# A change to a kernel

A Trainium2 kernel in Tile for eight cores. Each change is traced through the code before it is run; then its result is given, and at the end why.

## The inputs

From the reference program:

~~~python
kernel_name = 'mk_prb_d1_jaxref_r8_58ccf2'
~~~

The reference program's inputs, by name, type and shape, before any split over the cores:

~~~text
L0_attn_x: bfloat16 [2, 1024, 256]
L0_attn_W_q: bfloat16 [256, 256]
L0_attn_W_k: bfloat16 [256, 64]
L0_attn_W_v: bfloat16 [256, 64]
L0_attn_W_o: bfloat16 [256, 256]
L0_ffn_Wr: bfloat16 [256, 8]
L0_ffn_Wg: bfloat16 [8, 256, 256]
L0_ffn_Wu: bfloat16 [8, 256, 256]
L0_ffn_Wd: bfloat16 [8, 256, 256]
~~~

## The kernel

This version passes the check below.

~~~python
import math
import ml_dtypes
import numpy as np
import concourse.bass as bass
from concourse import mybir
BF = mybir.dt.bfloat16
F32 = mybir.dt.float32
ACT = mybir.ActivationFunctionType
ALU = mybir.AluOpType
AX = mybir.AxisListType
S = 1024
D = 256
NH = 16
NKV = 4
HD = 16
NE = 8
LIMIT = 7.0
EPS = 1e-5
DEN_LO = 1e-25
DEN_HI = 1e30
def input_shard_spec():
    return {"L0_attn_x": ("core_a", None, None)}
def rope_tables():
    pos = np.arange(S, dtype=np.float64)
    half = HD // 2
    freq = 1.0 / 10000.0 ** (np.arange(half) / half)
    ang = pos[None, :] * freq[:, None]
    c = np.repeat(np.cos(ang), 2, axis=0)
    s = np.repeat(np.sin(ang), 2, axis=0)
    csk = np.tile(np.concatenate([c, s], 0), (4, 1))
    cos = np.tile(c, (8, 1))
    sin = np.tile(s, (8, 1))
    csk2 = np.concatenate([csk, csk], 1).astype(ml_dtypes.bfloat16)
    cs = np.stack([cos, sin], 1).astype(ml_dtypes.bfloat16)
    return csk2, cs
def kernel(tc, ins, outs):
    nc = tc.nc
    x_d = ins["L0_attn_x"]
    out_d = outs[0]
    csk_np, cs_np = rope_tables()
    csk_d = nc.inline_tensor(csk_np, name="rope_k")
    cs_d = nc.inline_tensor(cs_np, name="rope_q")
    id_d = nc.inline_tensor(np.eye(128).astype(ml_dtypes.bfloat16), name="ident128")
    from contextlib import ExitStack
    with ExitStack() as st:
        const = st.enter_context(tc.sbuf_pool(name="const", bufs=1))
        work = st.enter_context(tc.sbuf_pool(name="work", bufs=4))
        epool = st.enter_context(tc.sbuf_pool(name="epool", bufs=14))
        ps = st.enter_context(tc.psum_pool(name="ps", bufs=1))
        count = [0]
        def bank(b, shape, dt=F32):
            count[0] += 1
            return ps.tile(shape, dt, offset=2048 * b, name="ps%d" % count[0])
        x_sb = const.tile([128, 8, D], BF, name="x_sb")
        cs = const.tile([128, 2, 256], BF, name="cs")
        csk = const.tile([128, S], BF, name="csk")
        pid = nc.sync.partition_id()
        off = nc.sync.snap((pid % 4) * 256)
        def load_x(b, o):
            nc.sync.dma_start(out=x_sb[:, 2 * b:2 * b + 2, :], in_=x_d[0, bass.ds(o, 256), :].rearrange("(t p) d -> p t d", p=128))
        load_x(0, off)
        offs = [off] + [nc.sync.snap(((pid + b) % 4) * 256) for b in range(1, 4)]
        for b in range(1, 4):
            load_x(b, offs[b])
        nc.sync.dma_start(out=cs[:], in_=cs_d[:, :, bass.ds(off, 256)])
        nc.sync.dma_start(out=csk[:], in_=csk_d[:, bass.ds(off, S)])
        wq = const.tile([128, 2, D], BF, name="wq")
        wk = const.tile([128, 2, 64], BF, name="wk")
        wv = const.tile([128, 2, 64], BF, name="wv")
        wr = const.tile([128, 2, NE], BF, name="wr")
        wo = const.tile([128, 2, D], BF, name="wo")
        ident = const.tile([128, 128], BF, name="ident")
        kp = "(k p) n -> p k n"
        eps_t = const.tile([128, 1], F32, name="eps_t")
        junk = const.tile([128, 1], F32, name="junk")
        nc.vector.memset(eps_t[:], EPS)
        nc.scalar.activation(junk[:], eps_t[:], ACT.Exp)
        nc.scalar.dma_start(out=wq[:], in_=ins["L0_attn_W_q"].rearrange(kp, p=128))
        nc.scalar.dma_start(out=ident[:], in_=id_d[:, :])
        nc.scalar.dma_start(out=wk[:], in_=ins["L0_attn_W_k"].rearrange(kp, p=128))
        nc.scalar.dma_start(out=wv[:], in_=ins["L0_attn_W_v"].rearrange(kp, p=128))
        nc.sync.dma_start(out=wr[:], in_=ins["L0_ffn_Wr"].rearrange(kp, p=128))
        wg = const.tile([128, NE, 2, D], BF, name="wg")
        wu = const.tile([128, NE, 2, D], BF, name="wu")
        wd = const.tile([128, NE, 2, D], BF, name="wd")
        ek = "e (k p) n -> p e k n"
        for e0 in range(0, NE, 2):
            for w, nm in ((wg, "L0_ffn_Wg"), (wu, "L0_ffn_Wu"), (wd, "L0_ffn_Wd")):
                nc.sync.dma_start(out=w[:, e0:e0 + 2], in_=ins[nm][e0:e0 + 2].rearrange(ek, p=128))
        nc.sync.dma_start(out=wo[:], in_=ins["L0_attn_W_o"].rearrange(kp, p=128))
        mhalf = const.tile([128, 1], F32, name="mhalf")
        ones = const.tile([128, 512], BF, name="ones")
        vaug = const.tile([128, 8, NKV, HD + 1], BF, name="vaug")
        wqa = const.tile([128, 2, NH, 2, HD], BF, name="wqa")
        wqb = const.tile([128, 2, NH, 2, HD], BF, name="wqb")
        wkx = const.tile([128, 2, NKV, 2, HD], BF, name="wkx")
        stats = const.tile([128, 8, 6], F32, name="stats")
        mv = const.tile([128, 8, 2], F32, name="mv")
        rstd = const.tile([128, 8], F32, name="rstd")
        kscale = const.tile([128, 2], F32, name="kscale")
        nmr = const.tile([128, 2], F32, name="nmr")
        xn = const.tile([128, 2, D], BF, name="xn")
        xnT = const.tile([128, 2, 256], BF, name="xnT")
        xT = const.tile([128, 2, S], BF, name="xT")
        csr = const.tile([128, 2, 256], BF, name="csr")
        wqc = const.tile([128, 2, D], BF, name="wqc")
        xs = const.tile([128, 6, D], BF, name="xs")
        wvc = const.tile([128, 2, 64], BF, name="wvc")
        kk = const.tile([128, S], BF, name="kk")
        qq = const.tile([128, 4, 256], BF, name="qq")
        lg = const.tile([128, 2, NE], F32, name="lg")
        wgt = const.tile([128, 2, NE], BF, name="wgt")
        wbc = const.tile([128, NE, 256], BF, name="wbc")
        act_t = const.tile([128, 2, NE, 2, 128], BF, name="act_t")
        fin = [const.tile([128, D + 2 * h], BF, name="fin%d" % h) for h in range(2)]
        every = [const.tile([128, 8, D + 2 * h], BF, name="every%d" % h) for h in range(2)]
        okays = const.tile([128, 2, NH], F32, name="okays")
        attn = const.tile([128, 2, NH, HD], BF, name="attn")
        avg = const.tile([128, 128], BF, name="avg")
        ones_f = const.tile([128, 128], F32, name="ones_f")
        def prep_consts():
            nc.gpsimd.memset(ones[:], 1.0)
            nc.gpsimd.memset(mhalf[:], -0.5)
            nc.gpsimd.memset(avg[:], 1.0 / D)
            nc.gpsimd.memset(ones_f[:], 1.0)
            nc.gpsimd.memset(vaug[:, :, :, HD:HD + 1], 1.0)
        def center_weights(b):
            cm = bank(b, [128, 384])
            def means(w, c0, n):
                for k in range(2):
                    nc.tensor.matmul(cm[:, c0:c0 + n], avg[:], w[:, k, :], start=(k == 0), stop=(k == 1))
            def center_q():
                means(wq, 0, D)
                nc.vector.tensor_tensor(wqc[:], wq[:], cm[:, 0:D].unsqueeze(1).to_broadcast([128, 2, D]), ALU.subtract)
            def center_k():
                means(wk, D, 64)
                out = wkx[:].rearrange("p k h u (i two) -> p k h u i two", two=2)
                w_p = wk[:].rearrange("p k (h i two) -> p k h i two", two=2, i=8)
                m_p = cm[:, D:D + 64].rearrange("p (h i two) -> p h i two", two=2, i=8)
                for k in range(2):
                    nc.vector.tensor_tensor(wkx[:, k, :, 0, :], wk[:, k].rearrange("p (h d) -> p h d", d=HD), cm[:, D:D + 64].rearrange("p (h d) -> p h d", d=HD), ALU.subtract)
                    nc.vector.tensor_tensor(out[:, k, :, 1, :, 0], m_p[:, :, :, 1], w_p[:, k, :, :, 1], ALU.subtract)
                    nc.vector.tensor_tensor(out[:, k, :, 1, :, 1], w_p[:, k, :, :, 0], m_p[:, :, :, 0], ALU.subtract)
            def center_v(b):
                cm = bank(b, [128, 64])
                for k in range(2):
                    nc.tensor.matmul(cm[:], avg[:], wv[:, k, :], start=(k == 0), stop=(k == 1))
                nc.vector.tensor_tensor(wvc[:], wv[:], cm[:].unsqueeze(1).to_broadcast([128, 2, 64]), ALU.subtract)
            return center_q, center_k, center_v
        wqb_v = wqb[:].rearrange("p k h u (i two) -> p (k h) u i two", two=2)
        wq_p = wqc[:].rearrange("p k (h i two) -> p (k h) i two", two=2, i=8)
        def wqa_copy():
            wqa_v = wqa[:].rearrange("p k h u d -> p (k h) u d")
            wq_h = wqc[:].rearrange("p k (h d) -> p (k h) d", d=HD).unsqueeze(2).to_broadcast([128, 2 * NH, 2, HD])
            nc.vector.tensor_copy(out=wqa_v, in_=wq_h)
        def wqb_odd(eng, u):
            f = eng.copy if eng is nc.scalar else eng.tensor_copy
            f(out=wqb_v[:, :, u, :, 1], in_=wq_p[:, :, :, 0])
        def wqb_even(eng, u):
            eng.tensor_scalar(out=wqb_v[:, :, u, :, 0], in0=wq_p[:, :, :, 1], scalar1=-1.0, scalar2=None, op0=ALU.mult)
        def ln_stats(t):
            nc.vector.bn_stats(out=stats[:, t, :], in_=x_sb[:, t, :])
        def ln_aggr(t):
            nc.vector.bn_aggr(out=mv[:, t, :], in_=stats[:, t, :])
        ms = const.tile([128, 8], F32, name="ms")
        mm2 = const.tile([128, 8], F32, name="mm2")
        sq = const.tile([128, D], BF, name="sq")
        def act_stats(t):
            nc.scalar.activation(sq[:], x_sb[:, t, :], ACT.Identity, scale=1.0 / D, accum_out=mv[:, t, 0:1])
            nc.scalar.activation(sq[:], x_sb[:, t, :], ACT.Square, scale=1.0 / 16, accum_out=ms[:, t:t + 1])
        def act_var(t0, t1):
            nc.gpsimd.tensor_tensor(mm2[:, t0:t1], mv[:, t0:t1, 0], mv[:, t0:t1, 0], ALU.mult)
            nc.gpsimd.tensor_tensor(mv[:, t0:t1, 1], ms[:, t0:t1], mm2[:, t0:t1], ALU.subtract)
        def ln_rstd(t0, t1):
            nc.gpsimd.tensor_scalar(out=rstd[:, t0:t1], in0=mv[:, t0:t1, 1], scalar1=0.0, scalar2=EPS, op0=ALU.max, op1=ALU.add)
            nc.gpsimd.tensor_tensor(rstd[:, t0:t1], rstd[:, t0:t1], mhalf[:].to_broadcast([128, t1 - t0]), ALU.pow)
        def key_scale(t):
            nc.gpsimd.tensor_scalar(out=kscale[:, t:t + 1], in0=rstd[:, t:t + 1], scalar1=0.25, scalar2=None, op0=ALU.mult)
        def scale_x(eng, t):
            eng.tensor_scalar(out=xs[:, t - 2, :], in0=x_sb[:, t, :], scalar1=rstd[:, t:t + 1], scalar2=0.0, op0=ALU.mult, op1=ALU.add)
        def own_norm(eng):
            nc.vector.scalar_tensor_tensor(nmr[:], mv[:, 0:2, 0], -1.0, rstd[:, 0:2], ALU.mult, ALU.mult)
            for t in range(2):
                eng.tensor_scalar(out=xn[:, t, :], in0=x_sb[:, t, :], scalar1=rstd[:, t:t + 1], scalar2=nmr[:, t:t + 1], op0=ALU.mult, op1=ALU.add)
        def query_tables(b, t):
            dg = work.tile([128, 128], F32, tag="dg", name="dg")
            nc.vector.tensor_scalar(out=dg[:], in0=ident[:], scalar1=rstd[:, t:t + 1], scalar2=None, op0=ALU.mult)
            bc = bank(b, [128, 128])
            nc.tensor.matmul(bc[:], ones_f[:], dg[:], start=True, stop=True)
            return lambda: nc.vector.tensor_tensor(csr[:, :, t * 128:(t + 1) * 128], cs[:, :, t * 128:(t + 1) * 128], bc[:].unsqueeze(1).to_broadcast([128, 2, 128]), ALU.mult)
        def transposes(b, dst, src, tiles, eng):
            n = len(tiles)
            pt = bank(b, [128, 2, n, 128], BF)
            for j, t in enumerate(tiles):
                for k in range(2):
                    nc.tensor.transpose(pt[:, k, j, :], src[:, t, k * 128:(k + 1) * 128], ident[:])
            view = pt[:].rearrange("p k t c -> p k (t c)")
            if eng is nc.scalar:
                eng.copy(out=dst, in_=view)
            else:
                eng.tensor_copy(out=dst, in_=view)
        def kproj(b, c0, n):
            pk = bank(b, [128, n])
            for k in range(2):
                nc.tensor.matmul(pk[:], wkx[:, k].rearrange("p h u d -> p (h u d)"), xT[:, k, c0:c0 + n], start=(k == 0), stop=(k == 1))
            return lambda: nc.vector.tensor_tensor(kk[:, c0:c0 + n], pk[:], csk[:, c0:c0 + n], ALU.mult)
        def vproj(b, t0, n):
            pv = bank(b, [128, n, 64])
            for t in range(n):
                for k in range(2):
                    nc.tensor.matmul(pv[:, t, :], xT[:, k, (t0 + t) * 128:(t0 + t + 1) * 128], wvc[:, k, :], start=(k == 0), stop=(k == 1))
            view = pv[:].rearrange("p t (g d) -> p t g d", d=HD)
            if t0 >= 2:
                return lambda: nc.vector.tensor_copy(out=vaug[:, t0:t0 + n, :, 0:HD], in_=view)
            rs = rstd[:, t0:t0 + n].unsqueeze(2).unsqueeze(3).to_broadcast([128, n, NKV, HD])
            return lambda: nc.vector.tensor_tensor(vaug[:, t0:t0 + n, :, 0:HD], view, rs, ALU.mult)
        def qproj(b, h, second):
            pq = bank(b, [128, 4, 128])
            src = wqb if second else wqa
            for rep in range(4):
                for k in range(2):
                    lhsT = src[:, k, rep * 4:rep * 4 + 4].rearrange("p h u d -> p (h u d)")
                    nc.tensor.matmul(pq[:, rep, :], lhsT, xT[:, k, h * 128:(h + 1) * 128], start=(k == 0), stop=(k == 1))
            q = work.tile([128, 4, 128], BF, tag="q%d" % second, bufs=2, name="q%d" % second)
            tab = csr[:, 1 if second else 0, h * 128:(h + 1) * 128].unsqueeze(1).to_broadcast([128, 4, 128])
            return q, lambda: nc.vector.tensor_tensor(q[:], pq[:], tab, ALU.mult)
        def qadd(h, qa, qb):
            nc.vector.tensor_tensor(qq[:, :, h * 128:(h + 1) * 128], qa[:], qb[:], ALU.add)
        def router_logits(b):
            prt = bank(b, [128, 3, NE])
            for t in range(2):
                for k in range(2):
                    nc.tensor.matmul(prt[:, t, :], xT[:, k, t * 128:(t + 1) * 128], wr[:, k, :], start=(k == 0), stop=(k == 1))
            for k in range(2):
                nc.tensor.matmul(prt[:, 2, :], ones[:, 0:128], wr[:, k, :], start=(k == 0), stop=(k == 1))
            rt = const.tile([128, 3, NE], F32, name="rt")
            mx = const.tile([128, 2, 8], F32, name="mx")
            negm = const.tile([128, 2], F32, name="negm")
            nm1 = const.tile([128, 2], F32, name="nm1")
            nc.vector.tensor_copy(out=rt[:], in_=prt[:])
            nc.vector.tensor_scalar(out=negm[:], in0=mv[:, 0:2, 0], scalar1=-1.0, scalar2=None, op0=ALU.mult)
            for t in range(2):
                nc.vector.scalar_tensor_tensor(lg[:, t, :], rt[:, 2, :], negm[:, t:t + 1], rt[:, t, :], ALU.mult, ALU.add)
            nc.vector.tensor_tensor(lg[:], lg[:], rstd[:, 0:2].unsqueeze(2).to_broadcast([128, 2, NE]), ALU.mult)
            for t in range(2):
                nc.vector.max(out=mx[:, t, :], in_=lg[:, t, :])
            nc.vector.tensor_scalar(out=nm1[:], in0=mx[:, :, 0], scalar1=-1.0, scalar2=None, op0=ALU.mult)
            return mx, nm1
        def router_exp(nm1):
            ex = const.tile([128, 2, NE], F32, name="ex")
            for t in range(2):
                nc.scalar.activation(ex[:, t, :], lg[:, t, :], ACT.Exp, bias=nm1[:, t:t + 1], scale=1.0)
            return ex
        def router_weights(mx, ex):
            msk = const.tile([128, 2, NE], F32, name="msk")
            den2 = const.tile([128, 2], F32, name="den2")
            for t in range(2):
                nc.vector.scalar_tensor_tensor(msk[:, t, :], lg[:, t, :], mx[:, t, 1:2], ex[:, t, :], ALU.is_ge, ALU.mult)
            nc.vector.tensor_reduce(out=den2[:], in_=msk[:], axis=AX.X, op=ALU.add)
            nc.vector.reciprocal(den2[:], den2[:])
            nc.vector.tensor_tensor(wgt[:], msk[:], den2[:].unsqueeze(2).to_broadcast([128, 2, NE]), ALU.mult)
        w_dram = st.enter_context(tc.tile_pool(name="dram", bufs=1, space=bass.MemoryType.DRAM)).tile([NE, 256], BF, name="w_dram")
        def w_broadcast(b):
            pw = bank(b, [NE, 256])
            for t in range(2):
                nc.tensor.matmul(pw[:, t * 128:(t + 1) * 128], wgt[:, t, :], ident[:], start=True, stop=True)
            wT = const.tile([NE, 256], BF, name="wT")
            nc.vector.tensor_scalar(out=wT[:], in0=pw[:], scalar1=0.5, scalar2=None, op0=ALU.mult)
            nc.sync.dma_start(out=w_dram[:, :], in_=wT[:])
            nc.sync.dma_start(out=wbc[:], in_=w_dram[:, :].unsqueeze(0).to_broadcast([128, NE, 256]))
        def ffn_mm(p, b=7):
            h, e = divmod(p, NE)
            gu = bank(b, [128, 2, 2, 128])
            for m, w in enumerate((wg, wu)):
                for c in range(2):
                    for k in range(2):
                        nc.tensor.matmul(gu[:, m, c, :], w[:, e, k, c * 128:(c + 1) * 128], xnT[:, k, h * 128:(h + 1) * 128], start=(k == 0), stop=(k == 1))
            return gu
        def ffn_evac(p, gu):
            g = work.tile([128, 2, 2, 128], BF, tag="gu", name="gu_sb")
            nc.vector.tensor_copy(out=g[:], in_=gu[:])
            return g
        def ffn_tanh(g):
            t = work.tile([128, 2, 128], F32, tag="t", name="t")
            nc.scalar.activation(t[:], g[:, 0], ACT.Tanh, scale=0.5)
            return t
        def ffn_uw(p, g, eng):
            h, e = divmod(p, NE)
            uw = work.tile([128, 2, 128], BF, tag="uw", name="uw")
            wb = wbc[:, e, h * 128:(h + 1) * 128].unsqueeze(1).to_broadcast([128, 2, 128])
            eng.tensor_tensor(uw[:], g[:, 1], wb, ALU.mult)
            return uw
        def ffn_gate(g, t):
            a = work.tile([128, 2, 128], BF, tag="a", name="a")
            nc.vector.scalar_tensor_tensor(a[:], t[:], 1.0, g[:, 0], ALU.add, ALU.mult)
            nc.vector.tensor_scalar(out=a[:], in0=a[:], scalar1=2 * LIMIT, scalar2=-2 * LIMIT, op0=ALU.min, op1=ALU.max)
            return a
        def ffn_act(p, a, uw, eng):
            h, e = divmod(p, NE)
            eng.tensor_tensor(act_t[:, h, e], a[:], uw[:], ALU.mult)
        def down(ps_, o, first=False):
            for p in ps_:
                h, e = divmod(p, NE)
                for c in range(2):
                    nc.tensor.matmul(o[:], act_t[:, h, e, c, :], wd[:, e, c, :], start=(first and p == ps_[0] and c == 0), stop=False)
        def scores(units, bufs, fill=0):
            out = [bank(2 * b, [128, 2, 512]) for b in bufs]
            for _ in range(fill):
                nc.tensor.matmul(out[0][:, 0, :], ones[:, 0:128], ones[:], start=True, stop=True)
            for n, buf in zip(units, out):
                s, j = divmod(n, 2)
                h, kt = divmod(s, 8)
                for g in (2 * j, 2 * j + 1):
                    p0 = 32 * g
                    nc.tensor.matmul(buf[:, g % 2, :], kk[p0:p0 + 32, kt * 128:(kt + 1) * 128], qq[p0:p0 + 32, :, h * 128:(h + 1) * 128], start=True, stop=True)
            return out
        last_unit = [-3, -2, -1]
        def scores_at(units, allowed, fill=0):
            bufs = []
            for u in units:
                b = min(allowed, key=lambda i: last_unit[i])
                last_unit[b] = u
                bufs.append(b)
            return scores(units, bufs, fill)
        def scores3(s, fill=0):
            return scores_at((2 * s, 2 * s + 1), (0, 1, 2), fill)
        def expo(sc, kt):
            e = epool.tile([128, 2, 4, 128], BF, tag="e", name="e")
            nc.scalar.activation(e[:].rearrange("p g r q -> p (g r q)"), sc[:].rearrange("p g q -> p (g q)"), ACT.Exp, scale=kscale[:, kt:kt + 1] if kt < 2 else 0.25)
            return e
        def av_step(step, e, av):
            kt, pair = divmod(step % 16, 2)
            for gi in range(2):
                g = 2 * pair + gi
                for rep in range(4):
                    hd = rep * 4 + g
                    nc.tensor.matmul(av[:, hd * (HD + 1):(hd + 1) * (HD + 1)], e[:, gi, rep, :], vaug[:, kt, g, :], start=(step % 16 == 0 and gi == 0 and rep == 0), stop=True, skip_group_check=True)
        NA = NH * (HD + 1)
        def attn_norm(h, av):
            view = av[:, 0:NA].rearrange("p (n d) -> p n d", d=HD + 1)
            rec = work.tile([128, NH], F32, tag="rec", name="rec")
            nc.vector.reciprocal(rec[:], view[:, :, HD])
            nc.vector.tensor_tensor(attn[:, h], view[:, :, 0:HD], rec[:].unsqueeze(2).to_broadcast([128, NH, HD]), ALU.mult)
        def attn_T(h, b):
            pt = bank(b, [128, 2, 128], BF)
            flat = attn[:, h].rearrange("p n d -> p (n d)")
            for k in range(2):
                nc.tensor.transpose(pt[:, k, :], flat[:, k * 128:(k + 1) * 128], ident[:])
            aT = work.tile([128, 2, 128], BF, tag="aT", name="aT")
            nc.vector.tensor_copy(out=aT[:], in_=pt[:])
            return aT
        def attn_out(h, aT, o):
            for k in range(2):
                nc.tensor.matmul(o[:], aT[:, k, :], wo[:, k, :], start=False, stop=(k == 1))
            nc.vector.tensor_tensor(fin[h][:, 0:D], o[:], x_sb[:, h, :], ALU.add)
        def exchange(h):
            with tc.collective(replica_groups=[list(range(8))], shared_outs=[every[h][:]], sems=1) as cc:
                (recv,) = cc.sems
                cc.remote_dma_broadcast_einops(every[h][:], fin[h][:], remote_sem=recv, repeat="R p f -> S p R f")
                cc.wait_inc(recv, 16, acquire=[every[h][:]])
            nc.sync.dma_start(out=out_d.rearrange("b (r t p) d -> t p (b r) d", p=128, t=2)[h], in_=every[h][:, :, 0:D])
        def check_rows(h, av):
            den = av[:, 0:NA].rearrange("p (n d) -> p n d", d=HD + 1)[:, :, HD]
            cl = work.tile([128, NH], F32, tag="cl", name="cl")
            nc.vector.tensor_scalar(out=cl[:], in0=den, scalar1=DEN_LO, scalar2=DEN_HI, op0=ALU.max, op1=ALU.min)
            nc.vector.tensor_tensor(okays[:, h], cl[:], den, ALU.is_equal)
        def pack_flag():
            okf = const.tile([128, 1], F32, name="okf")
            nc.vector.tensor_reduce(out=okf[:], in_=okays[:].rearrange("p h n -> p (h n)"), axis=AX.X, op=ALU.add)
            nc.vector.tensor_copy(out=fin[1][:, D:D + 2], in_=okf[:].to_broadcast([128, 2]))
        def read_flag(b):
            oks = const.tile([128, 1], F32, name="oks")
            okb = const.tile([128, 1], BF, name="okb")
            oki = const.tile([1, 1], mybir.dt.int32, name="oki")
            nc.vector.tensor_reduce(out=oks[:], in_=every[1][:, :, D], axis=AX.X, op=ALU.add)
            nc.vector.tensor_scalar(out=okb[:], in0=oks[:], scalar1=8.0 * 2 * NH, scalar2=None, op0=ALU.is_equal)
            pf = bank(b, [1, 1])
            nc.tensor.matmul(pf[:], okb[:], ones[:, 0:1], start=True, stop=True)
            nc.vector.tensor_copy(out=oki[:], in_=pf[:])
            return nc.values_load(oki[0:1, 0:1], min_val=0, max_val=128)
        def shifted_attention():
            for t in range(2):
                dg = work.tile([128, 128], F32, tag="dg", name="dg")
                nc.vector.tensor_scalar(out=dg[:], in0=ident[:], scalar1=rstd[:, t:t + 1], scalar2=None, op0=ALU.mult)
                bc = bank(0, [128, 128])
                nc.tensor.matmul(bc[:], ones_f[:], dg[:], start=True, stop=True)
                nc.vector.tensor_tensor(kk[:, t * 128:(t + 1) * 128], kk[:, t * 128:(t + 1) * 128], bc[:], ALU.mult)
            qflat = qq[:].rearrange("p r q -> p (r q)")
            attn_s = const.tile([128, 4 * 2 * 4 * HD], BF, name="attn_s")
            with tc.For_i(0, 8, 1) as u:
                qu = work.tile([128, 128], BF, tag="qu", name="qu")
                nc.vector.tensor_copy(out=qu[:], in_=qflat[:, bass.ds(u * 128, 128)])
                for g in range(4):
                    p0 = 32 * g
                    sc = bank(2 * (g % 2), [128, 2, 512])
                    for j in range(2):
                        nc.tensor.matmul(sc[:, j], qu[p0:p0 + 32, :], kk[p0:p0 + 32, j * 512:(j + 1) * 512], start=True, stop=True)
                    nmax = work.tile([128, 1], F32, tag="nmax", name="nmax")
                    den = work.tile([128, 1], F32, tag="den", name="den")
                    nc.vector.tensor_reduce(out=nmax[:], in_=sc[:].rearrange("p j n -> p (j n)"), axis=AX.X, op=ALU.max)
                    nc.vector.tensor_scalar(out=nmax[:], in0=nmax[:], scalar1=-0.25, scalar2=None, op0=ALU.mult)
                    pr = epool.tile([128, 2, 4, 128], BF, tag="e", name="e")
                    nc.scalar.activation(pr[:].rearrange("p g r q -> p (g r q)"), sc[:].rearrange("p j n -> p (j n)"), ACT.Exp, bias=nmax[:], scale=0.25, accum_out=den[:])
                    pt = bank(4 + g % 2, [128, 8, 128], BF)
                    for kt in range(8):
                        nc.tensor.transpose(pt[:, kt, :], pr[:, kt // 4, kt % 4, :], ident[:])
                    prT = epool.tile([128, 2, 4, 128], BF, tag="e", name="e")
                    nc.vector.tensor_copy(out=prT[:].rearrange("p g r q -> p (g r) q"), in_=pt[:])
                    pa = bank(6, [128, HD])
                    for kt in range(8):
                        nc.tensor.matmul(pa[:], prT[:, kt // 4, kt % 4, :], vaug[:, kt, g, 0:HD], start=(kt == 0), stop=(kt == 7))
                    nc.vector.reciprocal(den[:], den[:])
                    nc.vector.tensor_scalar(out=attn_s[:, bass.ds(u * 64 + g * HD, HD)], in0=pa[:], scalar1=den[:], scalar2=None, op0=ALU.mult)
            for h in range(2):
                nc.vector.tensor_copy(out=attn[:, h].rearrange("p (r g) d -> p r (g d)", g=4), in_=attn_s[:].rearrange("p (r t f) -> p r t f", r=4, t=2)[:, :, h, :])
                aT = attn_T(h, 7)
                o = bank(7, [128, D])
                down(list(range(8 * h, 8 * h + 8)), o, True)
                attn_out(h, aT, o)
                exchange(h)
        E = mybir.EngineType
        with tc.manual_schedule(engines={E.PE, E.Activation, E.DVE, E.Pool}):
            prep_consts()
            warm = bank(0, [128, 512])
            def spin(n):
                for _ in range(n):
                    nc.tensor.matmul(warm[:], ones[:, 0:128], ones[:], start=True, stop=True)
            spin(5)
            center_q, center_k, center_v = center_weights(1)
            center_q()
            transposes(4, xT[:, :, 0:256], x_sb, [0, 1], nc.scalar)
            ln_stats(0)
            ln_aggr(0)
            ln_rstd(0, 1)
            key_scale(0)
            wqa_copy()
            center_k()
            spin(4)
            k0 = kproj(5, 0, 256)
            wqb_odd(nc.scalar, 0)
            wqb_odd(nc.scalar, 1)
            qt = query_tables(3, 0)
            qa, qam = qproj(6, 0, 0)
            wqb_even(nc.vector, 0)
            wqb_even(nc.vector, 1)
            qt()
            qb, qbm = qproj(7, 0, 1)
            for t in range(1, 5):
                act_stats(t)
            qam()
            qbm()
            k0()
            qadd(0, qa, qb)
            act_var(1, 3)
            ln_rstd(1, 3)
            key_scale(1)
            scale_x(nc.gpsimd, 2)
            act_var(3, 5)
            ln_rstd(3, 5)
            es = {}
            sc = scores3(0, 6)
            center_v(4)
            for t in range(5, 8):
                ln_stats(t)
            for t in range(5, 8):
                ln_aggr(t)
            for t in (3, 4):
                scale_x(nc.gpsimd, t)
            ln_rstd(5, 8)
            es[0] = expo(sc[0], 0)
            nsc = scores3(1, 2)
            es[1] = expo(sc[1], 0)
            sc = nsc
            transposes(7, xT[:, :, 256:512], xs, [0, 1], nc.vector)
            km = kproj(6, 256, 256)
            km()
            for t in range(5, 8):
                scale_x(nc.vector, t)
            own_norm(nc.gpsimd)
            es[2] = expo(sc[0], 1)
            mx, nm1 = router_logits(7)
            nsc = scores3(2, 2)
            es[3] = expo(sc[1], 1)
            sc = nsc
            vm = vproj(6, 0, 2)
            vm()
            transposes(7, xT[:, :, 512:1024], xs, [2, 3, 4, 5], nc.vector)
            es[4] = expo(sc[0], 2)
            nsc = scores3(3, 2)
            km2 = kproj(6, 512, 512)
            km2()
            es[5] = expo(sc[1], 2)
            sc = nsc
            ex = router_exp(nm1)
            transposes(7, xnT[:], xn, [0, 1], nc.vector)
            router_weights(mx, ex)
            vm = vproj(6, 2, 6)
            vm()
            half0 = (10, 11, 12, 13, 14, 15, 16, 18)
            half1 = (19, 20, 22, 23, 24, 26, 27, 28)
            ffn_bank = [7, 7, 5, 4, 7, 5, 4, 7] + [5, 7] * 4
            narrow = (7, 8, 9, 10, 11, 12, 13, 14, 15)
            turn_at = 18
            downs_at = {20: [0, 1, 2, 3], 21: [4, 5, 6], 22: [7], 26: [8, 9], 27: [10], 28: [11], 29: [12], 30: [13], 31: [14]}
            on_vector = (21, 22, 31)
            ffn_at = {n: p for p, n in enumerate(half0 + half1)}
            gates, tanhs = [], []
            todo = list(range(6))
            av = o = None
            def av_steps(n, lim):
                for s_ in [s for s in todo[:n] if s < lim]:
                    av_step(s_, es[s_], av)
                    todo.remove(s_)
            def run_gates(eng):
                for p, g, uw, t in gates:
                    ffn_act(p, ffn_gate(g, t), uw, eng)
                gates.clear()
            def run_tanhs(n):
                for item in [i for i in tanhs if i[3] <= n]:
                    p, g, uw, _ = item
                    gates.append((p, g, uw, ffn_tanh(g)))
                    tanhs.remove(item)
            def piece(n):
                p = ffn_at[n]
                g = ffn_evac(p, ffn_mm(p, ffn_bank[p]))
                return p, g, ffn_uw(p, g, nc.vector if n in (22, 23) else nc.gpsimd)
            sc = {6: sc[0], 7: sc[1]}
            for n in range(6, 32):
                w, odd = divmod(n, 2)
                es[n] = expo(sc.pop(n), w % 8)
                if n < 31 and (n + 1) // 2 in narrow:
                    sc[n + 1] = scores_at((n + 1,), (0, 1))[0]
                elif n < 30 and not odd and w + 1 not in narrow:
                    sc[n + 2], sc[n + 3] = scores3(w + 1, 2 if n < 10 else 1)
                run_gates(nc.vector if n in on_vector else nc.gpsimd)
                if n == 6:
                    w_broadcast(7)
                elif n == 8:
                    query_tables(6, 1)()
                    qa, qam = qproj(7, 1, 0)
                    qb, qbm = qproj(6, 1, 1)
                    qam()
                    qbm()
                    qadd(1, qa, qb)
                    av = bank(6, [128, 512])
                if n >= 10:
                    if n == 18:
                        av = bank(6, [128, 512])
                    if n == 10:
                        item = piece(n)
                    av_steps(3 if n < 16 else 2, 16 if n < 18 else 32)
                    if n == 16:
                        attn_norm(0, av)
                        check_rows(0, av)
                if n in ffn_at and n > 10:
                    item = piece(n)
                if n == turn_at:
                    aT = attn_T(0, 4)
                if n in downs_at:
                    ps_ = downs_at[n]
                    if ps_[0] in (0, 8):
                        o = bank(4, [128, D])
                    down(ps_, o, ps_[0] in (0, 8))
                    if ps_[-1] == 7:
                        attn_out(0, aT, o)
                        exchange(0)
                run_tanhs(n)
                if n in ffn_at:
                    tanhs.append(item + (n + 2,))
                todo.append(n)
            late = [p for p in range(8, 16) if not any(p in v for v in downs_at.values())]
            av_steps(len(todo) - 1, 32)
            run_gates(nc.vector)
            down(late[:-1], o)
            av_steps(1, 32)
            run_tanhs(99)
            attn_norm(1, av)
            run_gates(nc.vector)
            aT = attn_T(1, 0)
            check_rows(1, av)
            pack_flag()
            down(late[-1:], o)
            attn_out(1, aT, o)
            exchange(1)
            good = read_flag(2)
        with tc.If(good != 128, preferred_fallthrough_block=False):
            shifted_attention()
~~~

## The check

Each version is built for the chip and then run in the instruction-level simulator with its race detector on. The run must end, and the outputs must be finite and agree with the reference within bounds. A version can fail by a data race, a semaphore race, a deadlock, NaN or inf, wrong values, a read of memory that it has not written, or a refusal by the build. The simulator fills memory that was never written with NaN and refuses most reads of bytes that still belong to an earlier tile. Tile gives a tile its slot at its first write; tiles of one tag take their slots in the order in which the code first writes them, while other ready work may be reordered; a deadlock over slots is found when the kernel is built.

## Change 1, to the kernel above

~~~diff
--- before.py
+++ after.py
@@ -498,10 +498,10 @@
             vm()
             half0 = (10, 11, 12, 13, 14, 15, 16, 18)
             half1 = (19, 20, 22, 23, 24, 26, 27, 28)
-            ffn_bank = [7, 7, 5, 4, 7, 5, 4, 7] + [5, 7] * 4
-            narrow = (7, 8, 9, 10, 11, 12, 13, 14, 15)
+            ffn_bank = [7, 7, 5, 4, 7, 5, 4, 7, 5, 7, 5, 7, 7, 7, 7, 7]
+            narrow = (7, 8, 9, 10, 11)
             turn_at = 18
-            downs_at = {20: [0, 1, 2, 3], 21: [4, 5, 6], 22: [7], 26: [8, 9], 27: [10], 28: [11], 29: [12], 30: [13], 31: [14]}
+            downs_at = {20: [0, 1, 2, 3], 21: [4, 5, 6], 22: [7], 30: [8, 9, 10, 11], 31: [12, 13, 14]}
             on_vector = (21, 22, 31)
             ffn_at = {n: p for p, n in enumerate(half0 + half1)}
             gates, tanhs = [], []
@@ -530,7 +530,7 @@
                 es[n] = expo(sc.pop(n), w % 8)
                 if n < 31 and (n + 1) // 2 in narrow:
                     sc[n + 1] = scores_at((n + 1,), (0, 1))[0]
-                elif n < 30 and not odd and w + 1 not in narrow:
+                if n < 30 and not odd and w + 1 not in narrow:
                     sc[n + 2], sc[n + 3] = scores3(w + 1, 2 if n < 10 else 1)
                 run_gates(nc.vector if n in on_vector else nc.gpsimd)
                 if n == 6:
~~~

### Trace

1. The diff, in order:
   - `ffn_bank` entries 8 to 15 go from `5,7,5,7,5,7,5,7` to `5,7,5,7,7,7,7,7`, so p=12 and p=14 move from bank 5 to bank 7.
   - `narrow` loses 12 to 15.
   - `downs_at` drops 26 to 29. Trip 30 takes `[8, 9, 10, 11]` and trip 31 takes `[12, 13, 14]`, so the second `o` in bank 4 starts at n=30.
   - `elif` becomes `if`, so one trip may now issue both a narrow score and a `scores3` pair.

2. Does every unit still get its scores once? At n=13, 14//2=7 is narrow and gives sc[14]; this runs on to n=22, where 23//2=11 gives sc[23]. Also at n=22, w+1=12 is not narrow, so `scores3(12, 1)` gives 24 and 25. Trips 24, 26 and 28 give 26/27, 28/29 and 30/31. Trip 30 is stopped by `n < 30`, and n=12 issues neither form. Every `sc.pop(n)` finds its key once.

3. Which PSUM buffers do they take? `last_unit` starts at [-3,-2,-1]. Units 0..13 take buffers 0,1,2,0,1,2,0,1,2,0,1,2,0,1, leaving [12,13,11]. Narrow units alternate: 14 in 0, 15 in 1, up to 22 in 0 and 23 in 1, leaving [22,23,11]. At n=22, unit 24 takes the minimum over (0,1,2), which is buffer 2 (11). Unit 25 takes buffer 0. `bank(2 * b, [128, 2, 512])` is 4096 bytes at offset 8192, so unit 24 covers banks 4 and 5.

4. Who holds bank 4 at that moment? `o = bank(4, [128, D])` is created at n=20, and `down` writes p=0..3 there with start on its first matmul. Trip 21 adds 4, 5 and 6. Trip 22 adds 7, then `attn_out(0, aT, o)` adds two matmuls and VectorE reads `o[:]` into `fin[0]`. In the loop text the score block comes before `if n in downs_at`. The first write of unit 24, the fill matmul `out[0][:, 0, :]`, is therefore issued on TensorE before the p=7 down, before attn_out's matmuls and before the VectorE read.

5. Can the order be saved by moving work? The loop stands in `tc.manual_schedule(engines={E.PE, E.Activation, E.DVE, E.Pool})`, which names all four compute engines, so the written order should hold on TensorE. The unit 24 tile overlaps `o` and needs its release, which depends on all accessors of `o`. The last of these is `nc.vector.tensor_tensor(fin[h][:, 0:D], o[:], ...)`. That read needs attn_out's matmuls, which stand behind the fill matmul in the same TensorE order. The Trainium skill's TensorE page states that matmuls start and complete in program order; only LDWEIGHTS is pulled ahead. The fill waits for VectorE and VectorE waits for matmuls after the fill: a closed cycle.

6. Was the same cycle present before the diff? There, units 14 to 31 were confined to `(0, 1)`, banks 0 to 3, so nothing in score code touched bank 4 while `o` lived. The shortened `narrow` opens it.

7. Bank 5 at n=22: `piece(22)` is p=10, `bank(5, ...)`, after unit 24. It needs expo(24) on ScalarE. ScalarE meets `run_tanhs(22)` (the n=20 item) and expo(23) first, and p=10's own tanh is due at 24 after expo(24). That would only stall, with no second cycle.

8. The later `o` at n=30: units 24 to 31 take buffers 2,0,1,2,0,1,2,0. Unit 30 in buffer 2 is read by `expo` at the top of trip 30, before `o = bank(4, ...)`, so that wait is met. For p=11 (n=23) the tanh is at 25 and the gate at 26, before trip 30. For p=14 (n=27) the tanh is at 29 and the gate at 30, before the down of 31. `late` is [15], and the empty `down(late[:-1], o)` issues nothing. Bank 7 for p=11..15 reuses one bank, each evacuated by `ffn_evac` before the next `ffn_mm`.

9. Weighing: the cycle of steps 4 and 5 follows from fixed bank numbers and program order, so it occurs on every schedule. Were the overlap let through instead, unit 24's start matmuls would overwrite the partial sums of `o`; the slot release makes a wait likelier. The forecast is a deadlock over bank 4 at trip 22, found at the build.

Verdict before the run: it deadlocks (chance of passing: 3 in 100).

### Result

The version deadlocked.

~~~text
concourse.bass_interp.DeadlockException: Deadlock detected!
Tile ps59_926 (needed by I-928, InstMatmult from kernel.py::309) is waiting for a slot of tag 'offset=8192 bytes=4096 bufs=1 align_bytes=32' of pool 'ps' (bufs=1); live tiles on the bytes of that tag's free slots: ps56_885.
If tiles on the same bytes must be live at the same time, give one of them other bytes, for example with offset= or a larger ring window.
Core 0, ins I-929, InstMatmult from kernel.py::315 deadlocked waiting for instruction I-928, InstMatmult from kernel.py::309 to start in instruction I-929
Core 0, ins I-930, InstMatmult from kernel.py::315 deadlocked waiting for instruction I-929, InstMatmult from kernel.py::315 to start in instruction I-930
Core 0, ins I-931, InstMatmult from kernel.py::315 deadlocked waiting for instruction I-930, InstMatmult from kernel.py::315 to start in instruction I-931
Core 0, ins I-937, InstMatmult from kernel.py::337 deadlocked waiting for instruction I-932, InstMatmult from kernel.py::315 to start in instruction I-937
Core 0, ins I-938, InstMatmult from kernel.py::337 deadlocked waiting for instruction I-937, InstMatmult from kernel.py::337 to start in instruction I-938
Core 0, ins I-939, InstMatmult from kernel.py::337 deadlocked waiting for instruction I-938, InstMatmult from kernel.py::337 to start in instruction I-939
Core 0, ins I-940, InstMatmult from kernel.py::337 deadlocked waiting for instruction I-937, InstMatmult from kernels/tile_own_e
~~~

## Trying a fix

Steps 4 and 5 found this fault: ps59_926 is unit 24's tile on banks 4 and 5, I-928 its fill matmul, and live ps56_885 is `o`. Unit 24 must avoid bank 4 until `attn_out(0, aT, o)` is read; dropping 12 from `narrow` broke that. The message is cut.

~~~diff
--- before.py
+++ after.py
@@ -500,5 +500,5 @@
             half1 = (19, 20, 22, 23, 24, 26, 27, 28)
             ffn_bank = [7, 7, 5, 4, 7, 5, 4, 7, 5, 7, 5, 7, 7, 7, 7, 7]
-            narrow = (7, 8, 9, 10, 11)
+            narrow = (7, 8, 9, 10, 11, 12)
             turn_at = 18
             downs_at = {20: [0, 1, 2, 3], 21: [4, 5, 6], 22: [7], 30: [8, 9, 10, 11], 31: [12, 13, 14]}
~~~

Units 24 and 25 now take buffers 0 and 1 at trips 23 and 24. Buffer 2 first returns for unit 26 at trip 24, after `o` is read and p=10 in bank 5 is evacuated. Units 27 to 31 take 0, 1, 2, 0, 1, each behind an earlier `expo`. Unit 29 is read before the second `o` at trip 30. Every unit is scored once. A later fault hidden by the deadlock remains the main risk, but the recount shows none. Chance of passing: 93 in 100.

The patched version passed the check.

The run confirms that the patched version passes the check; it was not run on a chip. The patch cures the fault for the check and keeps the new `ffn_bank` and `downs_at`, the `if` and the removal of 13 to 15 from `narrow`. It gives up the early pair at trip 22: units 24 and 25 stay single. Moving the down of p=7 to trip 21, whose gate is run there, is another place, untested.

## Why change 1 failed

The deciding rule is that a tile at a fixed PSUM offset waits for the last use of the tile that is live on its bytes, and that neither this use nor an instruction that it needs may stand behind the new tile's first write in an engine's fixed order. Here the use is VectorE's read of `o`, and the matmuls that it needs stand behind the fill matmul on TensorE. It comes from the message, the offsets in `bank` and the manual schedule. Before the change, `narrow` up to 15 kept units 14 to 31 in banks 0 to 3.

On a chip. The build stops while the instructions are being ordered, so no program exists and nothing reaches a chip.

The trace in hindsight. The forecast was right. Steps 3 to 5 decided it, and they hold. Step 9 left open whether the overlap would wait or overwrite; the message settles that it waits. Step 5 left the schedule's effect at "should hold"; the message's chain of matmuls, each waiting for an earlier one, settles it. Step 7's bank 5 stall was not run: in the patched version unit 24 is in buffer 0, and buffer 2 returns only at trip 24. Step 8's `downs_at` and bank 7 reuse are in the patched version, which passed, though its units 24 to 31 take buffers 0, 1, 2, 0, 1, 2, 0, 1 instead of those counted there.

To carry over. When a change lets a rotating buffer at fixed PSUM offsets widen onto banks that an accumulator also uses, list the accumulator's last access at each trip and check that the new tile's first write is not placed before it, or before an instruction that it needs, in an engine order that the schedule fixes.
